# Conditioned residual kernel: output stores moved to the scalar queue, and the x loads paced around the weight gather

A Trainium2 kernel in raw Bass, reviewed for correctness before it was run.

## The reference

~~~python
import numpy as np
import jax
import jax.numpy as jnp
def _softmax(x, axis=-1):
    return jax.nn.softmax(x, axis=axis)
def _gelu(x):
    return jax.nn.gelu(x, approximate=True)
def _silu(x):
    return jax.nn.silu(x)
def _sigmoid(x):
    return jax.nn.sigmoid(x)
def _layernorm(x, axis=-1, eps=1e-05):
    m = jnp.mean(x, axis=axis, keepdims=True)
    v = jnp.var(x, axis=axis, keepdims=True)
    return (x - m) / jnp.sqrt(v + eps)
def _scatter_add(tgt, idx, src, axis=0):
    return tgt.at[idx].add(src)
def _segment_sum(src, seg, n):
    return jax.ops.segment_sum(src, seg, n)
kernel_name = 'mk_cond_resid_d1_seqx_r4_102d6b'
def setup_inputs(seed: int=0):
    np.random.seed(seed)
    _w = jnp.asarray
    def _rec_inputs():
        import jax
        import jax.numpy as jnp
        _rk = jax.random.key(seed)
        x = -7.109e-05 + 0.9999 * jax.random.normal(jax.random.fold_in(_rk, 1), (64, 64, 512), jnp.float32)
        _lenS = 64 - jax.random.randint(jax.random.fold_in(_rk, 7), (64,), 0, max(1, 64 // 4) + 1, jnp.int32)
        _lenS2 = 64 - jax.random.randint(jax.random.fold_in(_rk, 8), (64,), 0, max(1, 64 // 4) + 1, jnp.int32)
        itok_B_1_198 = jax.random.randint(jax.random.fold_in(_rk, 11), (64,), 1, 199, jnp.int32)
        return (x, itok_B_1_198)
    x, itok_B_1_198 = _rec_inputs()
    def _L0_cond_setup():
        import jax, jax.numpy as jnp
        import numpy as np
        B, C, T = (128, 64, 512)
        S, D = (200, 64)
        key = jax.random.key(seed)
        k1, k2, k3 = jax.random.split(key, 3)
        x = jax.random.normal(k1, (B, C, T), dtype=jnp.float32)
        conditions = jax.random.randint(k2, (B,), 0, S, dtype=jnp.int64)
        weights = jax.random.normal(k3, (S, C, D), dtype=jnp.float32) / jnp.sqrt(jnp.float32(C))
        return {'x': x, 'conditions': conditions, 'weights': weights}
    _L0_cond_all = _L0_cond_setup()
    _L0_cond_in = {k: v for k, v in _L0_cond_all.items() if k in ('weights',)}
    del _L0_cond_all
    return {'x': x, 'itok_B_1_198': itok_B_1_198, 'L0_cond_weights': _L0_cond_in['weights']}
def reference(x, itok_B_1_198, L0_cond_weights):
    import jax
    import jax.numpy as jnp
    def _L0_cond_ref(x, conditions, weights):
        import jax, jax.numpy as jnp
        import numpy as np
        B, C, T = (128, 64, 512)
        S, D = (200, 64)
        w = weights[conditions]
        return jnp.einsum('bct,bcd->bdt', x, w)
    x = x + _L0_cond_ref(x, itok_B_1_198, L0_cond_weights)
    return x
_drawn_inputs = setup_inputs
def setup_inputs(seed=0):
    import zlib
    import numpy as np
    out = dict(_drawn_inputs(seed))
    spreads = {}
    factors = {}
    for name, (base, spread) in spreads.items():
        noise = np.random.default_rng([zlib.crc32(name.encode()), seed]).standard_normal(out[name].shape)
        drawn = base * np.exp(spread * noise) if base else spread * noise
        out[name] = jnp.asarray(drawn.astype(out[name].dtype))
    for name, factor in factors.items():
        out[name] = (out[name] * factor).astype(out[name].dtype)
    return out
~~~

## The kernel before

This version passed the check below.

~~~python
import concourse.bass as bass
from concourse import mybir
from contextlib import ExitStack
def conditioned_residual_kernel(nc: bass.Bass, x: bass.AP, conditions: bass.AP, weights: bass.AP, out: bass.AP):
    fp32 = mybir.dt.float32
    i32 = mybir.dt.int32
    ALU = mybir.AluOpType
    B, C, T = x.shape
    S, _, D = weights.shape
    PAIR = 2
    P = PAIR * C
    PAIRS = B // PAIR
    Q = 32
    K = C // Q
    U = 8
    TURNS = PAIRS // U
    CH = 2
    NCH = U // CH
    WG = 4
    NWG = U // WG
    x_rows = x.rearrange("(n two) c t -> (two c) n t", two=PAIR)
    out_rows = out.rearrange("(n two) c t -> (two c) n t", two=PAIR)
    condition_of = conditions.rearrange("(n two) one -> two n one", two=PAIR)
    table = weights.rearrange("s (k c) d -> (s k) (c d)", k=K)
    ctx = ExitStack()
    with ctx:
        def sbuf(name, shape, dtype):
            return ctx.enter_context(nc.sbuf_tensor(name, shape, dtype))
        def semaphore(name):
            return ctx.enter_context(nc.semaphore(name))
        x_sb = sbuf("x_sb", [P, PAIRS, T], fp32)
        condition = sbuf("condition", [P, 1], i32)
        piece = sbuf("piece", [P, 1], fp32)
        table_row = sbuf("table_row", [P, 1], i32)
        gathered = sbuf("gathered", [P, Q * D], fp32)
        w_all = sbuf("w_all", [P, D, PAIRS], fp32)
        w_diag = sbuf("w_diag", [P, U, PAIR * D], fp32)
        product = [ctx.enter_context(nc.psum_tensor(f"product{s}", [P, T], fp32)) for s in range(U)]
        x_loaded = [semaphore(f"x_loaded{j}") for j in range(NCH)]
        condition_loaded = semaphore("condition_loaded")
        pieces_set = semaphore("pieces_set")
        rows_known = semaphore("rows_known")
        w_gathered = semaphore("w_gathered")
        w_transposed = semaphore("w_transposed")
        w_zeroed = semaphore("w_zeroed")
        w_placed = semaphore("w_placed")
        multiplied = semaphore("multiplied")
        added = semaphore("added")
        stored = semaphore("stored")
        block = ctx.enter_context(nc.Block())
        def load_conditions(engine, h):
            engine.dma_start(condition[h * C:(h + 1) * C, :],
                             condition_of[h:h + 1, :, :].to_broadcast([K, PAIRS, 1]),
                             allow_slow_non_contiguous=True).then_inc(condition_loaded, 16)
        @block.sync
        def _(sp):
            def load(turn, j):
                at = turn * U + j * CH
                sp.dma_start(x_sb[:, bass.ds(at, CH), :], x_rows[:, bass.ds(at, CH), :]).then_inc(x_loaded[j], 16)
            def store(turn, j):
                at = turn * U + j * CH
                sp.wait_ge(added, at + CH)
                sp.dma_start(out_rows[:, bass.ds(at, CH), :], x_sb[:, bass.ds(at, CH), :]).then_inc(stored, 16)
            load_conditions(sp, 0)
            for j in range(NCH):
                load(0, j)
            with sp.Fori(0, TURNS - 1) as turn:
                for j in range(NCH):
                    sp.wait_ge(x_loaded[j], turn * 16 + 16)
                    load(turn + 1, j)
                for j in range(NCH):
                    store(turn, j)
            for j in range(NCH):
                store(TURNS - 1, j)
            sp.wait_ge(stored, 16 * TURNS * NCH)
        @block.scalar
        def _(act):
            def place(turn, g, done):
                if done is not None:
                    act.wait_ge(multiplied, done * U + (g + 1) * WG)
                for h in range(PAIR):
                    rows = slice(h * C, (h + 1) * C)
                    nc.scalar.copy(w_diag[rows, g * WG:(g + 1) * WG, h * D:(h + 1) * D],
                                   w_all[rows, :, bass.ds(turn * U + g * WG, WG)].rearrange("p d n -> p n d")
                                   ).then_inc(w_placed, 1)
            load_conditions(act, 1)
            act.wait_ge(w_transposed, 1)
            for g in range(NWG):
                place(0, g, None)
            with act.Fori(0, TURNS - 1) as done:
                for g in range(NWG):
                    place(done + 1, g, done)
        @block.gpsimd
        def _(pool):
            nc.gpsimd.memset(w_diag[C:P, :, 0:D], 0.0).then_inc(w_zeroed, 1)
            pool.wait_ge(rows_known, 1)
            nc.gpsimd.indirect_dma_start(gathered[:, :], None, table,
                                         bass.IndirectOffsetOnAxis(ap=table_row[:, 0:1], axis=0)
                                         ).then_inc(w_gathered, 16)
        @block.tensor
        def _(pe):
            def multiply(turn, s, done):
                if s % CH == 0:
                    pe.wait_ge(x_loaded[s // CH], turn * 16 + 16)
                if s % WG == 0:
                    pe.wait_ge(w_placed, turn * (NWG * PAIR) + (s // WG + 1) * PAIR)
                if done is not None:
                    pe.wait_ge(added, done * U + (s + 1))
                nc.tensor.matmul(product[s][:, :], w_diag[:, s, :], x_sb[:, bass.ds(turn * U + s, 1), :],
                                 start=True, stop=True).then_inc(multiplied, 1)
            pe.wait_ge(w_zeroed, 2)
            for s in range(U):
                multiply(0, s, None)
            with pe.Fori(0, TURNS - 1) as done:
                for s in range(U):
                    multiply(done + 1, s, done)
        @block.vector
        def _(dve):
            for q in range(P // Q):
                nc.vector.memset(piece[q * Q:(q + 1) * Q, :], float(q % K)).then_inc(pieces_set, 1)
            nc.vector.memset(w_diag[0:C, :, D:PAIR * D], 0.0).then_inc(w_zeroed, 1)
            dve.wait_ge(pieces_set, P // Q)
            dve.wait_ge(condition_loaded, 16 * PAIR)
            nc.vector.tensor_scalar(table_row[:, :], condition[:, :], float(K), piece[:, 0:1],
                                    ALU.mult, ALU.add).then_inc(rows_known, 1)
            dve.wait_ge(w_gathered, 16)
            nc.vector.transpose(w_all[:, :, :], gathered[:, :].rearrange("p (c d) -> p d c", d=D)
                                ).then_inc(w_transposed, 1)
            with dve.Fori(0, TURNS) as turn:
                for s in range(U):
                    dve.wait_ge(multiplied, turn * U + (s + 1))
                    xs = x_sb[:, bass.ds(turn * U + s, 1), :]
                    nc.vector.tensor_tensor(xs, product[s][:, :].unsqueeze(1), xs, ALU.add).then_inc(added, 1)
def kernel(x, itok_B_1_198, L0_cond_weights):
    import numpy as np
    import concourse.bacc as bacc
    from concourse.bass_utils import run_bass_kernel_spmd
    nc = bacc.Bacc("TRN2", target_bir_lowering=False, num_devices=1)
    arrays = {"x": np.ascontiguousarray(x),
              "conditions": np.ascontiguousarray(itok_B_1_198).reshape(-1, 1),
              "weights": np.ascontiguousarray(L0_cond_weights)}
    args = [nc.dram_tensor(name, a.shape, mybir.dt.from_np(a.dtype), kind="ExternalInput").ap()
            for name, a in arrays.items()]
    out = nc.dram_tensor("out", x.shape, mybir.dt.float32, kind="ExternalOutput").ap()
    conditioned_residual_kernel(nc, *args, out)
    result = run_bass_kernel_spmd(nc, [arrays], core_ids=[0])
    return result.results[0]["out"]
~~~

## The change

The loads of x and the stores of the result are split over two DMA-issuing engines, so that a load never queues behind a store's wait. The sync engine only loads x, and the scalar engine fetches the conditions, places the weights and stores finished pairs between placements. Only the first two chunks of x are issued before the weight gather. The rest wait for a signal from the gather instruction, so that the gather does not queue behind bulk traffic. The last chunk is stored one pair at a time to shorten the tail.

~~~diff
--- before.py
+++ after.py
@@ -17,8 +17,9 @@
     CH = 2
     NCH = U // CH
     WG = 4
     NWG = U // WG
+    AHEAD = 2
     x_rows = x.rearrange("(n two) c t -> (two c) n t", two=PAIR)
     out_rows = out.rearrange("(n two) c t -> (two c) n t", two=PAIR)
     condition_of = conditions.rearrange("(n two) one -> two n one", two=PAIR)
     table = weights.rearrange("s (k c) d -> (s k) (c d)", k=K)
@@ -39,41 +40,30 @@
         x_loaded = [semaphore(f"x_loaded{j}") for j in range(NCH)]
         condition_loaded = semaphore("condition_loaded")
         pieces_set = semaphore("pieces_set")
         rows_known = semaphore("rows_known")
+        gather_started = semaphore("gather_started")
         w_gathered = semaphore("w_gathered")
         w_transposed = semaphore("w_transposed")
         w_zeroed = semaphore("w_zeroed")
         w_placed = semaphore("w_placed")
         multiplied = semaphore("multiplied")
         added = semaphore("added")
         stored = semaphore("stored")
         block = ctx.enter_context(nc.Block())
-        def load_conditions(engine, h):
-            engine.dma_start(condition[h * C:(h + 1) * C, :],
-                             condition_of[h:h + 1, :, :].to_broadcast([K, PAIRS, 1]),
-                             allow_slow_non_contiguous=True).then_inc(condition_loaded, 16)
         @block.sync
         def _(sp):
             def load(turn, j):
                 at = turn * U + j * CH
                 sp.dma_start(x_sb[:, bass.ds(at, CH), :], x_rows[:, bass.ds(at, CH), :]).then_inc(x_loaded[j], 16)
-            def store(turn, j):
-                at = turn * U + j * CH
-                sp.wait_ge(added, at + CH)
-                sp.dma_start(out_rows[:, bass.ds(at, CH), :], x_sb[:, bass.ds(at, CH), :]).then_inc(stored, 16)
-            load_conditions(sp, 0)
             for j in range(NCH):
+                if j == AHEAD:
+                    sp.wait_ge(gather_started, 1)
                 load(0, j)
-            with sp.Fori(0, TURNS - 1) as turn:
+            with sp.Fori(0, TURNS - 1) as before:
                 for j in range(NCH):
-                    sp.wait_ge(x_loaded[j], turn * 16 + 16)
-                    load(turn + 1, j)
-                for j in range(NCH):
-                    store(turn, j)
-            for j in range(NCH):
-                store(TURNS - 1, j)
-            sp.wait_ge(stored, 16 * TURNS * NCH)
+                    sp.wait_ge(x_loaded[j], before * 16 + 16)
+                    load(before + 1, j)
         @block.scalar
         def _(act):
             def place(turn, g, done):
                 if done is not None:
@@ -82,22 +72,36 @@
                     rows = slice(h * C, (h + 1) * C)
                     nc.scalar.copy(w_diag[rows, g * WG:(g + 1) * WG, h * D:(h + 1) * D],
                                    w_all[rows, :, bass.ds(turn * U + g * WG, WG)].rearrange("p d n -> p n d")
                                    ).then_inc(w_placed, 1)
-            load_conditions(act, 1)
+            def store(turn, s, n):
+                at = turn * U + s
+                act.wait_ge(added, at + n)
+                act.dma_start(out_rows[:, bass.ds(at, n), :], x_sb[:, bass.ds(at, n), :]).then_inc(stored, 16)
+            for h in range(PAIR):
+                act.dma_start(condition[h * C:(h + 1) * C, :],
+                              condition_of[h:h + 1, :, :].to_broadcast([K, PAIRS, 1]),
+                              allow_slow_non_contiguous=True).then_inc(condition_loaded, 16)
             act.wait_ge(w_transposed, 1)
             for g in range(NWG):
                 place(0, g, None)
-            with act.Fori(0, TURNS - 1) as done:
+            with act.Fori(0, TURNS - 1) as turn:
                 for g in range(NWG):
-                    place(done + 1, g, done)
+                    place(turn + 1, g, turn)
+                    for s in range(g * WG, (g + 1) * WG, CH):
+                        store(turn, s, CH)
+            for s in range(0, U - CH, CH):
+                store(TURNS - 1, s, CH)
+            for s in range(U - CH, U):
+                store(TURNS - 1, s, 1)
+            act.wait_ge(stored, 16 * ((TURNS * U - CH) // CH + CH))
         @block.gpsimd
         def _(pool):
             nc.gpsimd.memset(w_diag[C:P, :, 0:D], 0.0).then_inc(w_zeroed, 1)
             pool.wait_ge(rows_known, 1)
             nc.gpsimd.indirect_dma_start(gathered[:, :], None, table,
-                                         bass.IndirectOffsetOnAxis(ap=table_row[:, 0:1], axis=0)
-                                         ).then_inc(w_gathered, 16)
+                                         bass.IndirectOffsetOnAxis(ap=table_row[:, 0:1], axis=0),
+                                         engine_sem=gather_started).then_inc(w_gathered, 16)
         @block.tensor
         def _(pe):
             def multiply(turn, s, done):
                 if s % CH == 0:
~~~

## The check

The check is the build for the chip, then a run in the instruction-level simulator with its race detector on. The run must end, and the outputs must be finite and agree with the reference within bounds. The ways it can end:

A. it passes
B. a data race: two accesses to the same memory (SBUF, PSUM or DRAM) that nothing orders, a PSUM bank conflict among them
C. a semaphore race: a wait that different increments can meet, or an increment or clear that is not ordered with a wait and can change what the wait sees
D. deadlock or hang: instructions wait on each other for ever, whether the build finds the cycle, the simulator stops, or the run times out
E. NaN or inf turns up in an output or on the way
F. wrong values: finite, but they differ from the reference by more than the check allows
G. a read of memory that was never written or still holds another tile's data, or an access out of bounds
H. the build refuses the kernel: no space, an operand or instruction that the hardware rules do not allow, or a check of the builder such as low-precision accumulation
I. the chip stops the program with an error

## The review, before the run

The sizes are B=64, C=64, T=512, PAIRS=32, U=8, TURNS=4, CH=2, NCH=4, WG=4 and NWG=2.

**`x_sb`.** It holds all 32 pairs (64 KiB per partition), so no slot is reused and a load never overwrites data awaiting a store. Removing the stores from the sync engine therefore removes no needed ordering. Each pair passes from load to PE (`x_loaded`), then to DVE (`multiplied`), then to the ACT store (`act.wait_ge(added, at + n)`). DVE adds in pair order, so `added >= at+n` covers every pair stored.

**`x_loaded[j]`.** Sync waits `before * 16 + 16` before issuing `load(before + 1, j)`, for `before` = 0, 1, 2. Only one load per semaphore is in flight, and thresholds 16, 32, 48 and 64 can each be met by one DMA alone. Loads may now run far ahead of PE, but its `wait_ge` stays satisfied. PE waits for 64 on every semaphore, so no load is left in flight at the end.

**`stored`.** The loop issues 3×2×2 = 12 stores. The tail issues s=0,2,4 (3 stores) and then s=6,7 singly (2 stores), for 17 in all, or 272. The wait is 16×((32−2)/2+2) = 272. Only the full total is awaited, so stores sharing the semaphore are harmless. The stores cover pairs 0–23, 24–29, 30 and 31 exactly once.

**Deadlock through ACT.** ACT now blocks on `added` between placements.
- `place(turn+1, 0, turn)` needs `multiplied >= 8*turn+4`. Those matmuls use weights placed earlier.
- The stores after g=0 need `added` up to 8·turn+4. DVE supplies this from `multiplied` alone and never waits on ACT inside its loop.
- `place(turn+1, 1, turn)` needs `multiplied >= 8*turn+8`, and the second-half weights for that turn are already in place.
- For turn 1, PE needs `w_placed >= 6` at s=0 and 8 at s=4. ACT reaches both without needing any turn-1 matmul.

Later turns repeat this pattern, so there is no cycle.

**Startup.** ACT issues both condition loads first. DVE waits for 32, sets `table_row` and raises `rows_known`; Pool then gathers. None of this depends on the chunks held behind `sp.wait_ge(gather_started, 1)`. Both condition DMAs share one semaphore, but only the full 32 is awaited.

**`w_diag`, `w_all`, PSUM.** The overwrite of `w_diag` is still guarded by `multiplied`. The zero halves are guarded by `w_zeroed >= 2`. `w_placed` rises by 2 per group against `turn*4 + (g+1)*2`. The eight products fill one bank each, and PE still waits for `added` before reuse. The new ACT work is DMA issue and waits, so it adds no PSUM access.

**`gathered`.** DVE still waits for `w_gathered >= 16`, the full completion count, before the transpose. The early `gather_started` signal releases only x loads, which touch other memory, so its exact moment does not affect correctness.

**Shapes and engines.** ACT may issue HWDGE DMAs, as the Trainium skill's "DMA: Bandwidth & Descriptors" states. The previous kernel already used register-valued offsets and waits for the same stores on SP, and a condition load on ACT. The one-pair slices are [128, 1, 512] on both sides. Arithmetic and dtypes are unchanged.

**Least trusted place.** `engine_sem=gather_started` beside `.then_inc(w_gathered, 16)` is the only new construct. It must be accepted by the builder and raise the semaphore by at least 1 when Pool finishes its part. If it were not accepted, the build would refuse. If it never fired, sync would hang with x chunks 2 and 3 unloaded. Its name and the way it is used fit an issue-side increment separate from DMA completion, and nothing in the code contradicts that.

Chances: A 85%, B 3%, C 3%, D 3%, E 0.5%, F 1%, G 0.5%, H 3.5%, I 0.5%.

Forecast: A

## The result

The version passed the check.

## Which parts matter

Each of these was run through the same check:

- the change without its part at lines 90 to 99 (from `with act.Fori(0, TURNS - 1) as done:`) of the kernel before: deadlocked ("DeadlockException: Deadlock detected! / simulate(): machine quiescent with 5 timeline(s) still parked — deadlock: /   core 0 I-198: parked on SemWait { wait: SyncWait { sync_type: semaphore, id: 102, ant_name: Some("x_loaded2"), wait_mode: sem_ge_imm, wait_value: Some(16), wait_reg: None }, receive_overhead_ns: 12 }")

## Why

**The signal that releases the loads.** Sync issues chunks 0 and 1, then meets `sp.wait_ge(gather_started, 1)` at `j == AHEAD`. The only thing that raises `gather_started` is `engine_sem=gather_started` on Pool's gather.

The run with a part left out decides this place. Lines 90 to 99 of the earlier kernel run from ACT's loop to the end of the gather call. That version therefore has the old gather, without the signal, and the old ACT loop, without any store. In code order:
- Sync loads chunks 0 and 1 and parks before chunk 2.
- PE multiplies s=0 to 3 and parks at s=4, on `x_loaded[2]`.
- The report names this wait: `x_loaded2`, `wait_value: Some(16)`.

PE waits for a load that sync has not issued. Sync waits for an increment that no instruction gives. This is a missing signal, not a cycle. By counting, DVE would stand at `multiplied` 5 and ACT at 8. The report prints only one of its five waits.

The full version ended, so the builder accepted the argument and the semaphore reached 1. Its moment is free for correctness. It releases only loads into `x_sb`, and DVE's transpose still stands behind `dve.wait_ge(w_gathered, 16)`.

The signal also cannot wait on the loads it holds back. The gather needs `rows_known`, which needs the conditions. ACT now issues both condition loads first, and neither needs x.

**Stores inside ACT's program.** ACT now places weights and also waits on `added`. The stores in the loop are for `turn`, while the placements are for `turn + 1`. All weights of `turn` are placed before its first store: by the prologue for turn 0, and by the trip before for the others. PE and DVE can therefore finish `turn` without ACT going further. Issuing a turn's stores ahead of that turn's own placements would have closed a cycle (not run).

**Load, multiply, add, store.** `x_sb` holds all 32 pairs, so no load overwrites data awaiting a store. PE waits for the load, DVE waits for `multiplied` before adding in place, and ACT waits `added >= at + n` before storing. DVE adds in pair order, so the count identifies the pairs. Waiting on `at` alone would have let a store read pairs still being added to (not run).

**One load in flight per semaphore.** `sp.wait_ge(x_loaded[j], before * 16 + 16)` stands before `load(before + 1, j)`. Without it, increments of two loads could mix under PE's wait (not run).

**The final count.** The loop makes 3×2×2 = 12 stores, and the tail makes 3 of two pairs and 2 of one pair. That is 17 stores, or 272, and the wait computes to 16×(30/2+2) = 272. The old formula, `16 * TURNS * NCH`, gives 256 and would not have covered all 17 stores (not run).

**What is not settled.** The left-out part joins the signal with all the stores. The deadlock came first, so that run says nothing of the stores taken alone. Their safety rests on the waits and the count above and on the full pass. No run shows when the signal fires, or whether the new order is faster.

## On a chip

Nothing shown states when `engine_sem` fires on a chip; by the code, its moment affects only when chunk 2 of x and the loads queued after it start, provided it fires at all. The Trainium skill's "DMA: Bandwidth & Descriptors" says that DMAs from all issuing engines share the same 16 DMA engines and interleave, so a pass in the simulator does not show that the pacing or the split of loads and stores saves time.

## The review in hindsight

The forecast was right. The step that decided it was following each wait to a producer that does not depend on anything the waiter does after that wait: the gather needs the conditions and nothing of x, and ACT's stores are for `turn` while its placements are for `turn + 1`.

The review gave least trust to `engine_sem=gather_started` and wrote that if it never fired "sync would hang with x chunks 2 and 3 unloaded." The run without it and without the stores stopped with a wait on `x_loaded2`, the semaphore of the first of those chunks. The count of 17 stores against 272 was worked out rather than taken from the formula.

That the builder accepts `engine_sem`, and that it increments the semaphore, was inferred from its name and use; the review said so and left a chance for H and D. The pass settled it for the build and the simulator. No real flaw shows.

## What to carry to other kernels

When a change makes one engine wait for a new start signal, find the single instruction that raises it and check that this instruction needs nothing held behind the wait. Here, with the signal and the stores left out, the tool named a wait further down, on a load never issued, so trace a parked wait back to the engine that should have fed it. Release readers of DMA data only on the full completion count, as the Trainium skill's "DMA: Bandwidth & Descriptors" requires; an earlier signal may pace unrelated work.
